# A change to a kernel

A Trainium2 kernel in Tile for eight cores. Each change is traced through the code before it is run; then its result is given, and at the end why.

## The inputs

From the reference program:

~~~python
kernel_name = 'mk_prb_d1_jaxref_r8_1775c2'
~~~

The reference program's inputs, by name, type and shape, before any split over the cores:

~~~text
L0_attn_hidden_states: bfloat16 [8, 256, 128]
L0_attn_Wq: bfloat16 [128, 128]
L0_attn_Wf: bfloat16 [128, 128]
L0_attn_Wi: bfloat16 [128, 128]
L0_attn_g_weight: bfloat16 [128]
L0_attn_Wo: bfloat16 [128, 128]
L0_ffn_centroids: bfloat16 [8, 128]
L0_ffn_Wp: bfloat16 [128, 128]
L0_ffn_bp: bfloat16 [128]
L0_ffn_W1: bfloat16 [8, 128, 512]
L0_ffn_b1: bfloat16 [8, 512]
L0_ffn_W2: bfloat16 [8, 512, 128]
L0_ffn_b2: bfloat16 [8, 128]
~~~

## The kernel

This version passes the check below.

~~~python
import concourse.bass as bass
import concourse.tile as tile
from concourse import mybir
from concourse.libnrt import (
    PhysicalAddress,
    get_dma_mask_from_physical,
    logical_to_physical_core_id,
)
F32 = mybir.dt.float32
F16 = mybir.dt.float16
BF16 = mybir.dt.bfloat16
U32 = mybir.dt.uint32
ALU = mybir.AluOpType
ACT = mybir.ActivationFunctionType
ENG = mybir.EngineType
H = 8
DK = 16
D = 128
T = 256
E = 8
F = 512
NTOK = 11
def input_shard_spec():
    return {"L0_attn_hidden_states": (("core_a", "core_b", "hbm"), None, None)}
def kernel(tc: tile.TileContext, ins: dict, outs: list) -> None:
    nc = tc.nc
    out = outs[0]
    x_d = ins["L0_attn_hidden_states"]
    V, S, P, PE, SP = nc.vector, nc.scalar, nc.gpsimd, nc.tensor, nc.sync
    with (
        tc.sbuf_pool(name="const", bufs=1) as cp,
        tc.sbuf_pool(name="work", bufs=1) as wp,
        tc.psum_pool(name="ph", bufs=2) as php,
        tc.psum_pool(name="py", bufs=2) as pyp,
        tc.psum_pool(name="pd", bufs=3) as pdp,
        tc.psum_pool(name="po", bufs=1) as pop,
        tc.manual_schedule(engines={ENG.PE, ENG.Activation, ENG.DVE, ENG.Pool, ENG.SP}),
    ):
        x = cp.tile([128, 2, D], BF16, name="x")
        wf = cp.tile([D, D], BF16, name="wf")
        wq = cp.tile([D, D], BF16, name="wq")
        wi = cp.tile([D, D], BF16, name="wi")
        wo = cp.tile([D, D], BF16, name="wo")
        wpj = cp.tile([D, D], BF16, name="wpj")
        gw = cp.tile([D, 1], BF16, name="gw")
        bp = cp.tile([D, 1], BF16, name="bp")
        cen = cp.tile([128, D], BF16, name="cen")
        otk = cp.tile([128, 2, H, DK], BF16, name="otk")
        b1c = cp.tile([128, E, 4], BF16, name="b1c")
        b2 = cp.tile([128, 2, D], BF16, name="b2")
        w1 = cp.tile([D, E, F], BF16, name="w1")
        w2 = cp.tile([128, E, 4, D], BF16, name="w2")
        land = cp.tile([128, 8, 2 * D], BF16, name="land")
        onesf = cp.tile([128, 128], F32, name="onesf")
        onesb = cp.tile([128, 1], BF16, name="onesb")
        identf = cp.tile([128, 128], F32, name="identf")
        identb = cp.tile([128, 128], BF16, name="identb")
        iden16 = cp.tile([128, 128], F16, name="iden16")
        bo = cp.tile([128, H], BF16, name="bo")
        bow = cp.tile([128, H, DK], BF16, name="bow")
        zb = cp.tile([128, 144], BF16, name="zb")
        pwn = cp.tile([128, 2], F32, name="pwn")
        pwh = cp.tile([128, 4], F32, name="pwh")
        epst = cp.tile([128, 1], F32, name="epst")
        iot = cp.tile([128, E], U32, name="iot")
        xT = cp.tile([D, T + 1], F16, name="xT")
        dx = cp.tile([D, T], F16, name="dx")
        wie = cp.tile([D, DK, H, DK], BF16, name="wie")
        dum = cp.tile([128, 512], BF16, name="dum")
        scr = cp.tile([128, 2], F32, name="scr")
        combp = wp.tile([128, 128], F32, name="combp")
        w1v = ins["L0_ffn_W1"].rearrange("e d f -> d e f")
        w2v = ins["L0_ffn_W2"].rearrange("e (p j) d -> p e j d", j=4)
        SP.dma_start(out=x[:], in_=x_d[0].rearrange("(p i) d -> p i d", i=2))
        V.memset(cen[:].bitcast(U32), 0)
        S.dma_start(out=cen[0:E, :], in_=ins["L0_ffn_centroids"][:, :])
        SP.dma_start(out=wi[:], in_=ins["L0_attn_Wi"][:, :])
        S.dma_start(out=wf[:], in_=ins["L0_attn_Wf"][:, :])
        V.memset(dum[:].bitcast(U32), 0)
        V.memset(epst[:], 1e-5)
        V.memset(xT[:, 0:1], 0.0)
        V.memset(land[:].bitcast(F32), 0.0)
        V.memset(onesb[:], 1.0)
        SP.dma_start(out=wpj[:], in_=ins["L0_ffn_Wp"][:, :])
        SP.dma_start(out=wq[:], in_=ins["L0_attn_Wq"][:, :])
        SP.dma_start(out=bp[:], in_=ins["L0_ffn_bp"][:].rearrange("(p o) -> p o", o=1))
        SP.dma_start(out=b1c[:], in_=ins["L0_ffn_b1"].rearrange("e (p j) -> p e j", j=4))
        SP.dma_start(out=w1[:, 0:1], in_=w1v[:, 0:1])
        SP.dma_start(out=w2[:, 0:1], in_=w2v[:, 0:1])
        SP.dma_start(out=w1[:, 1:3], in_=w1v[:, 1:3])
        SP.dma_start(out=w2[:, 1:3], in_=w2v[:, 1:3])
        SP.dma_start(out=w1[:, 3:5], in_=w1v[:, 3:5])
        SP.dma_start(out=w2[:, 3:5], in_=w2v[:, 3:5])
        SP.dma_start(out=gw[:], in_=ins["L0_attn_g_weight"][:].rearrange("(p o) -> p o", o=1))
        SP.dma_start(out=w1[:, 5:8], in_=w1v[:, 5:8])
        SP.dma_start(out=wo[:], in_=ins["L0_attn_Wo"][:, :])
        SP.dma_start(out=w2[:, 5:8], in_=w2v[:, 5:8])
        P.memset(onesf[:], 1.0)
        P.affine_select(out=identf[:], in_=onesf[:], pattern=[[-1, 128]], compare_op=ALU.is_equal,
                        fill=0.0, base=0, channel_multiplier=1)
        P.tensor_copy(iden16[:], identf[:])
        P.tensor_copy(identb[:], identf[:])
        P.memset(pwn[:], -0.5)
        P.memset(pwh[:], 0.5)
        P.memset(zb[:], 0.0)
        P.memset(bo[:], 0.125)
        P.affine_select(out=bo[:], in_=bo[:], pattern=[[-DK, H]], compare_op=ALU.is_ge,
                        fill=0.0, base=0, channel_multiplier=1)
        P.affine_select(out=bo[:], in_=bo[:], pattern=[[DK, H]], compare_op=ALU.is_ge,
                        fill=0.0, base=DK - 1, channel_multiplier=-1)
        P.iota(iot[:], pattern=[[1, E]], base=0, channel_multiplier=0)
        P.memset(b2[:].bitcast(U32), 0)
        P.memset(combp[:], 0.0)
        P.memset(otk[:], 0.0)
        for i in range(2):
            SP.dma_start(out=b2[8 * i : 8 * i + 8, i], in_=ins["L0_ffn_b2"][:, :])
        S.activation(scr[:, 0:1], epst[:], ACT.Sqrt)
        warm = php.tile([128, 512], F32, name="warm", tag="h")
        for _ in range(8):
            PE.matmul(warm[:], lhsT=dum[:, 0:128], rhs=dum[:], start=True, stop=True)
        cj = wp.tile([128, D], F16, name="cj")
        cs = wp.tile([128, 1], F32, name="cs")
        cm_ = wp.tile([128, 1], F32, name="cm_")
        ci = wp.tile([128, 1], F32, name="ci")
        csq = wp.tile([128, D], BF16, name="csq")
        wiv = wi[:].rearrange("d (h j) -> d j h", j=DK)
        def widen(c, eng):
            dst = wie[:, 4 * c : 4 * c + 4]
            src = wiv[:, 4 * c : 4 * c + 4].unsqueeze(3).to_broadcast([D, 4, H, DK])
            eng.tensor_copy(dst, src)
        st = wp.tile([128, 2, 6], F32, name="st")
        mv = wp.tile([128, 2, 2], F32, name="mv")
        for i in range(2):
            V.bn_stats(out=st[:, i], in_=x[:, i])
        for i in range(2):
            V.bn_aggr(out=mv[:, i], in_=st[:, i])
        V.scalar_tensor_tensor(csq[:], in0=cen[:], scalar=1.0, in1=cen[:], op0=ALU.mult, op1=ALU.mult,
                               accum_out=cs[:])
        P.tensor_scalar(cm_[:], cs[:], 1e-14, None, op0=ALU.max)
        P.tensor_tensor(ci[:], cm_[:], pwn[:, 0:1], op=ALU.pow)
        P.tensor_scalar(ci[:], ci[:], 0.95, 1.0, op0=ALU.mult, op1=ALU.min)
        widen(0, P)
        P.tensor_scalar(cj[:], cen[:], ci[:], None, op0=ALU.mult)
        widen(1, P)
        P.tensor_copy(zb[:, 15:143:DK], bo[:])
        P.tensor_copy(bow[:], bo[:].unsqueeze(2).to_broadcast([128, H, DK]))
        sd = wp.tile([128, 2], F32, name="sd")
        rstd = wp.tile([128, 2], F32, name="rstd")
        S.activation(sd[:], mv[:, :, 1], ACT.Sqrt, bias=epst[:])
        S.activation(scr[:, 1:2], epst[:], ACT.Gelu)
        V.reciprocal(rstd[:], sd[:])
        xn = wp.tile([128, 2, D], F16, name="xn")
        for i in range(2):
            V.tensor_scalar(xn[:, i], x[:, i], mv[:, i, 0:1], rstd[:, i : i + 1],
                            op0=ALU.subtract, op1=ALU.mult)
        xtp = [pop.tile([D, 128], F16, name="xtp0", tag="o"), pyp.tile([D, 128], F16, name="xtp1", tag="y")]
        for i in range(2):
            PE.transpose(xtp[i][:], xn[:, i], iden16[:])
        rps = pdp.tile([128, 3, 16], F32, name="rps", tag="d")
        PE.matmul(rps[:, 2, 0:8], lhsT=cs[:].to_broadcast([128, 128]), rhs=identf[:, 0:8], start=True, stop=True)
        xTt = xT[:, 1 : T + 1]
        V.tensor_copy(xT[:, 1 : T + 1 : 2], xtp[0][:])
        S.activation(xT[:, 2 : T + 1 : 2], xtp[1][:], ACT.Copy)
        fps = pdp.tile([128, T], F32, name="fps", tag="d")
        PE.matmul(fps[:], lhsT=wf[:], rhs=xTt, start=True, stop=True)
        V.tensor_tensor(dx[:], xT[:, 0:T], xTt, op=ALU.subtract)
        xp = pyp.tile([D, T], F32, name="xp", tag="y")
        PE.matmul(xp[:], lhsT=wpj[:], rhs=xTt, start=True, stop=True)
        qps = pyp.tile([128, T], F32, name="qps", tag="y")
        PE.matmul(qps[:], lhsT=wq[:], rhs=xTt, start=True, stop=True)
        tf = wp.tile([128, T], F32, name="tf")
        a = wp.tile([128, T], F32, name="a")
        tq = wp.tile([128, T], F32, name="tq")
        q = wp.tile([128, T], BF16, name="q")
        bpf = wp.tile([D, 1], F32, name="bpf")
        xps = wp.tile([D, T], F16, name="xps")
        xpq = wp.tile([D, T], BF16, name="xpq")
        dtiles = {}
        def dpair(j2):
            dps = pdp.tile([128, 2, T], F32, name="dps", tag="d")
            for jj in range(2):
                PE.matmul(dps[:, jj], lhsT=wie[:, 2 * j2 + jj].rearrange("d h k -> d (h k)"), rhs=dx[:],
                          start=True, stop=True)
            dtiles[j2] = dps
        us = wp.tile([128, DK, T], BF16, name="us")
        qus = wp.tile([128, DK, T], BF16, name="qus")
        def scan(j):
            V.tensor_tensor_scan(us[:, j], dtiles[j // 2][:, j % 2], a[:], 0.0, op0=ALU.add, op1=ALU.mult)
        def qmul(j, eng, n=1):
            if n == 1:
                eng.tensor_tensor(qus[:, j], us[:, j], q[:], op=ALU.mult)
            else:
                eng.tensor_tensor(qus[:, j : j + n], us[:, j : j + n],
                                  q[:].unsqueeze(1).to_broadcast([128, n, T]), op=ALU.mult)
        hps_of = {}
        hs = wp.tile([128, 2 * E, 2, T], BF16, name="hs")
        def mm1(n):
            e, h2 = divmod(n, 2)
            hps = php.tile([128, 2, T], F32, name="hps", tag="h")
            for k in range(2):
                j = 2 * h2 + k
                PE.matmul(hps[:, k], lhsT=w1[:, e, j::4], rhs=xTt, start=True, stop=True)
            hps_of[n] = hps
        def gelu(n):
            e, h2 = divmod(n, 2)
            for k in range(2):
                S.activation(hs[:, n, k], hps_of[n][:, k], ACT.Gelu,
                             bias=b1f[:, e, 2 * h2 + k : 2 * h2 + k + 1])
        yps = {}
        def mm2(n):
            e, h2 = divmod(n, 2)
            g = e // 2
            if n % 4 == 0:
                yps[g] = pyp.tile([128, 2, 2, D], F32, name="yps", tag="y")
            for i in range(2):
                for k in range(2):
                    PE.matmul(yps[g][:, e % 2, i], lhsT=hs[:, n, k, i::2], rhs=w2[:, e, 2 * h2 + k],
                              start=(n % 4 == 0 and i == 0 and k == 0),
                              stop=(n % 4 == 3 and i == 1 and k == 1), skip_group_check=True)
        def red(j):
            if j < NTOK:
                for i in range(2):
                    PE.matmul(otok[:, i, :, j], lhsT=qus[:, j, i::2], rhs=bo[:], start=True, stop=True)
            else:
                for i in range(2):
                    PE.matmul(ops[i][:], lhsT=zb[:, 15 - j : 143 - j], rhs=qus[:, j, i::2], start=False,
                              stop=(j == DK - 1), skip_group_check=True)
        yc = wp.tile([128, E // 2, 2, 2, D], BF16, name="yc")
        def combine(g, eng, e2s=(0, 1)):
            if eng is S:
                for e2 in e2s:
                    for i in range(2):
                        S.activation(yc[:, g, e2, i], yps[g][:, e2, i], ACT.Copy,
                                     scale=comb[:, i, 2 * g + e2 : 2 * g + e2 + 1])
            else:
                lo, n = e2s[0], len(e2s)
                eng.tensor_tensor(yc[:, g, lo : lo + n], yps[g][:, lo : lo + n],
                                  comb[:, :, 2 * g + lo : 2 * g + lo + n].rearrange("p i e -> p e i").unsqueeze(3)
                                  .to_broadcast([128, n, 2, D]), op=ALU.mult)
        def gather(g):
            for e2 in range(2):
                PE.matmul(rest_ps, lhsT=identb[:],
                          rhs=yc[:, g, e2].rearrange("p i d -> p (i d)"), start=False,
                          stop=(g == 3 and e2 == 1), skip_group_check=True)
        rt = wp.tile([128, 2, 9], F32, name="rt")
        ss = wp.tile([128, 2], F32, name="ss")
        sm = wp.tile([128, 2], F32, name="sm")
        xn2 = wp.tile([128, 2], F32, name="xn2")
        cn2 = wp.tile([128, E], F32, name="cn2")
        omc = wp.tile([128, E], F32, name="omc")
        base = wp.tile([128, 2, E], F32, name="base")
        df = wp.tile([128, 2, E], F32, name="df")
        dn = wp.tile([128, 2, E], F32, name="dn")
        na = wp.tile([128, 2, E], F32, name="na")
        mx = wp.tile([128, 2, 8], F32, name="mx")
        mi = wp.tile([128, 2, 8], U32, name="mi")
        ar = wp.tile([128, 2, 2], F32, name="ar")
        zm = wp.tile([128, 2, 2], F32, name="zm")
        z = wp.tile([128, 2, 2], F32, name="z")
        rc = wp.tile([128, 2], F32, name="rc")
        tw = wp.tile([128, 2, 2], F32, name="tw")
        cm = wp.tile([128, 2, 2, E], F32, name="cm")
        comb = combp[:, 0:16].rearrange("p (i e) -> p i e", i=2)
        cT = wp.tile([D, E], F16, name="cT")
        b1f = wp.tile([128, E, 4], F32, name="b1f")
        gwf = wp.tile([D, 1], F32, name="gwf")
        wog = wp.tile([D, D], BF16, name="wog")
        qv = wp.tile([128, T], BF16, name="qv")
        S.activation(bpf[:], bp[:], ACT.Copy)
        S.activation(tf[:], fps[:], ACT.Tanh, scale=0.5)
        S.activation(xps[:], xp[:], ACT.Identity, bias=bpf[:])
        S.activation(xpq[:], xp[:], ACT.Square, bias=bpf[:])
        V.tensor_scalar(cn2[:], rps[:, 2, 0:8], 0.9025, None, op0=ALU.min)
        V.tensor_scalar(omc[:], rps[:, 2, 0:8], 0.9025, 1.0, op0=ALU.min, op1=ALU.subtract)
        V.tensor_copy(b1f[:], b1c[:])
        V.tensor_scalar(a[:], tf[:], 0.5, 0.5, op0=ALU.mult, op1=ALU.add)
        dpair(0)
        mm1(0)
        ctp = pdp.tile([D, 128], F16, name="ctp", tag="d")
        PE.transpose(ctp[:], cj[:], iden16[:])
        S.activation(cT[:], ctp[:, 0:E], ACT.Copy)
        S.activation(tq[:], qps[:], ACT.Tanh, scale=0.5)
        for i in range(2):
            PE.matmul(rps[:, i, 0:1], lhsT=xpq[:, i::2], rhs=onesb[:], start=True, stop=True)
        for i in range(2):
            PE.matmul(rps[:, i, 1:9], lhsT=xps[:, i::2], rhs=cT[:], start=True, stop=True)
        mm1(1)
        dpair(1)
        scan(0)
        gelu(0)
        V.tensor_scalar(ss[:], rps[:, 0:2, 0], 1e-14, None, op0=ALU.max)
        V.tensor_scalar(xn2[:], rps[:, 0:2, 0], 0.9025, None, op0=ALU.min)
        V.tensor_copy(rt[:, :, 0:8], rps[:, 0:2, 1:9])
        widen(2, P)
        P.tensor_tensor(sm[:], ss[:], pwn[:], op=ALU.pow)
        P.tensor_scalar(sm[:], sm[:], -1.9, -2.0, op0=ALU.mult, op1=ALU.max)
        P.tensor_tensor(df[:], rt[:, :, 0:8], sm[:].unsqueeze(2).to_broadcast([128, 2, E]), op=ALU.mult)
        scan(1)
        gelu(1)
        V.scalar_tensor_tensor(dn[:], in0=xn2[:].unsqueeze(2).to_broadcast([128, 2, E]), scalar=1.0,
                               in1=omc[:].unsqueeze(1).to_broadcast([128, 2, E]), op0=ALU.subtract, op1=ALU.mult)
        V.tensor_tensor(base[:], xn2[:].unsqueeze(2).to_broadcast([128, 2, E]),
                        cn2[:].unsqueeze(1).to_broadcast([128, 2, E]), op=ALU.add)
        V.tensor_scalar(dn[:], dn[:], 1e-7, None, op0=ALU.add)
        V.reciprocal(dn[:], dn[:])
        P.tensor_tensor(df[:], df[:], base[:], op=ALU.add)
        P.tensor_tensor(df[:], df[:], dn[:], op=ALU.mult)
        P.tensor_scalar(na[:], df[:], 5e-8, -2.0, op0=ALU.max, op1=ALU.mult)
        widen(3, P)
        mm1(2)
        scan(2)
        V.scalar_tensor_tensor(q[:], in0=tq[:], scalar=1.0, in1=qps[:], op0=ALU.add, op1=ALU.mult)
        gelu(2)
        for i in range(2):
            V.max(out=mx[:, i], in_=na[:, i])
        V.scalar_tensor_tensor(zm[:], in0=mx[:, :, 0:2], scalar=-2.0, in1=mx[:, :, 0:2], op0=ALU.add, op1=ALU.mult)
        P.tensor_scalar(ar[:], mx[:, :, 0:2], -1.0, 1.0, op0=ALU.mult, op1=ALU.add)
        P.tensor_tensor(z[:], zm[:], pwh[:].rearrange("p (a b) -> p a b", a=2), op=ALU.pow)
        dpair(2)
        mm1(3)
        mm2(0)
        scan(3)
        gelu(3)
        mm1(4)
        vq = pop.tile([128, 2, T], F32, name="vq", tag="o")
        PE.matmul(vq[:, 0], lhsT=wi[:], rhs=xTt, start=True, stop=True)
        PE.matmul(vq[:, 1], lhsT=bow[:].rearrange("p h k -> p (h k)"), rhs=q[:], start=True, stop=True)
        vsb = wp.tile([128, T], F32, name="vsb")
        mm2(1)
        scan(4)
        P.tensor_tensor(z[:], z[:], ar[:], op=ALU.add)
        S.activation(vsb[:], vq[:, 0], ACT.Copy)
        gelu(4)
        V.reciprocal(rc[:], z[:, :, 1])
        V.max_index(out=mi[:, 0], in_max=mx[:, 0], in_values=na[:, 0])
        V.tensor_tensor(rc[:], rc[:], z[:, :, 0], op=ALU.mult)
        V.max_index(out=mi[:, 1], in_max=mx[:, 1], in_values=na[:, 1])
        V.tensor_scalar(tw[:, :, 0], rc[:], 1.0, None, op0=ALU.add)
        V.tensor_tensor(cm[:], iot[:].unsqueeze(1).unsqueeze(1).to_broadcast([128, 2, 2, E]),
                        mi[:, :, 0:2].unsqueeze(3).to_broadcast([128, 2, 2, E]), op=ALU.is_equal)
        V.reciprocal(tw[:, :, 0], tw[:, :, 0])
        for j in range(4):
            qmul(j, P)
        dpair(3)
        mm1(5)
        mm2(2)
        scan(5)
        V.tensor_tensor(qv[:], vq[:, 1], vsb[:], op=ALU.mult)
        V.tensor_tensor(tw[:, :, 1], rc[:], tw[:, :, 0], op=ALU.mult)
        P.tensor_copy(gwf[:], gw[:])
        gelu(5)
        mm1(6)
        mm2(3)
        scan(6)
        V.tensor_tensor(cm[:], cm[:], tw[:].unsqueeze(3).to_broadcast([128, 2, 2, E]), op=ALU.mult)
        gelu(6)
        for j in range(4, 7):
            qmul(j, P)
        dpair(4)
        mm1(7)
        mm2(4)
        scan(7)
        V.tensor_tensor(comb, cm[:, :, 0], cm[:, :, 1], op=ALU.add)
        qmul(7, P)
        gelu(7)
        mm1(8)
        otok = pop.tile([128, 2, H, DK], F32, name="otok", tag="o")
        mm2(5)
        red(0)
        combine(0, V)
        scan(8)
        qmul(8, P)
        gelu(8)
        dpair(5)
        mm1(9)
        mm2(6)
        red(1)
        scan(9)
        qmul(9, P)
        gelu(9)
        mm1(10)
        mm2(7)
        cbp = pdp.tile([128, 128], F32, name="cbp", tag="d")
        PE.transpose(cbp[:], combp[:], identf[:])
        cbT = wp.tile([128, 128], BF16, name="cbT")
        combine(1, V)
        scan(10)
        qmul(10, P)
        gelu(10)
        S.activation(cbT[:], cbp[:], ACT.Copy)
        mm1(11)
        mm2(8)
        red(2)
        scan(11)
        qmul(11, P)
        gelu(11)
        S.activation(wog[:], wo[:], ACT.Copy, scale=gwf[:])
        mm1(12)
        mm2(9)
        red(3)
        gelu(12)
        mm1(13)
        dpair(6)
        scan(12)
        qmul(12, P)
        mm2(10)
        red(4)
        scan(13)
        qmul(13, P)
        gelu(13)
        mm1(14)
        rest_t = pdp.tile([128, T], F32, name="rest_ps", tag="d")
        rest_ps = rest_t[:]
        PE.matmul(rest_ps, lhsT=identb[:], rhs=x[:].rearrange("p i d -> p (i d)"),
                  start=True, stop=False, skip_group_check=True)
        for i in range(2):
            PE.matmul(rest_ps[:, 128 * i : 128 * i + 128], lhsT=cbT[:], rhs=b2[:, i], start=False, stop=False,
                      skip_group_check=True)
        gather(0)
        gelu(14)
        mm1(15)
        dpair(7)
        mm2(11)
        red(5)
        red(6)
        gather(1)
        scan(14)
        gelu(15)
        mm2(12)
        red(7)
        mm2(13)
        red(8)
        red(9)
        mm2(14)
        red(10)
        S.activation(otk[:, :, :, 0:NTOK], otok[:, :, :, 0:NTOK], ACT.Copy)
        combine(2, S)
        scan(15)
        qmul(14, V)
        qmul(15, V)
        mm2(15)
        ops = [pdp.tile([128, 128], F32, name="ops0", tag="d"), php.tile([128, 128], F32, name="ops1", tag="h")]
        for i in range(2):
            PE.matmul(ops[i][:], lhsT=identb[:], rhs=qv[:, i::2], start=True, stop=False, skip_group_check=True)
        for i in range(2):
            PE.matmul(ops[i][:], lhsT=otk[:, i].rearrange("p h j -> p (h j)"), rhs=identb[:],
                      start=False, stop=False, skip_group_check=True)
        for j in range(NTOK, DK):
            red(j)
        gather(2)
        combine(3, V)
        osb = wp.tile([128, 2, 128], BF16, name="osb")
        osq = wp.tile([128, 2, 128], BF16, name="osq")
        S.activation(osq[:, 1], ops[1][:], ACT.Square)
        V.tensor_copy(osb[:, 1], ops[1][:])
        S.activation(osq[:, 0], ops[0][:], ACT.Square)
        V.tensor_copy(osb[:, 0], ops[0][:])
        os2 = php.tile([128, 2], F32, name="os2", tag="h")
        for i in (1, 0):
            PE.matmul(os2[:, i : i + 1], lhsT=osq[:, i], rhs=onesb[:], start=True, stop=True)
        gather(3)
        aps = pdp.tile([128, 2, D], F32, name="aps", tag="d")
        for i in (1, 0):
            PE.matmul(aps[:, i], lhsT=osb[:, i], rhs=wog[:], start=True, stop=True)
        var = wp.tile([128, 2], F32, name="var")
        rs = wp.tile([128, 2], F32, name="rs")
        S.activation(var[:], os2[:], ACT.Identity, scale=1.0 / D, bias=epst[:])
        P.tensor_tensor(rs[:], var[:], pwn[:], op=ALU.pow)
        rest = wp.tile([128, T], F32, name="rest")
        S.activation(rest[:], rest_ps, ACT.Copy)
        mine = wp.tile([128, 2, D], BF16, name="mine")
        for i in range(2):
            V.scalar_tensor_tensor(mine[:, i], in0=aps[:, i], scalar=rs[:, i : i + 1],
                                   in1=rest[:, D * i : D * i + D], op0=ALU.mult, op1=ALU.add)
        outv = out.rearrange("r (p i) d -> p r (i d)", i=2)
        mine_f = mine[:].rearrange("p i d -> p (i d)")
        SP.dma_start(out=outv[:, 0], in_=mine_f)
        with tc.collective(replica_groups=[list(range(8))], shared_outs=[land[:]], sems=1) as cc:
            for arm in tc.SwitchCoreId([mybir.EngineType.Pool]):
                rank = arm.logical % 8
                base = arm.logical - rank
                root = logical_to_physical_core_id(base, arm.node_id_4, trn_type="TRN2")
                phys = int(arm) % 128
                if rank == 0:
                    total = 0
                    for r in range(1, 8):
                        src = logical_to_physical_core_id(base + r, arm.node_id_4, trn_type="TRN2")
                        total += bin(get_dma_mask_from_physical(src, root)).count("1")
                    cc.wait_entry_barrier(synchronizes=[land[:]])
                    cc.wait_inc(cc.sems[0], total, acquire=[land[:]])
                else:
                    pa = PhysicalAddress.from_phys(root, node_id=arm.node_id_4)
                    cc.remote_dma(land[:, rank, :], mine_f, remote_sem=cc.sems[0], pid=pa.pnc,
                                  routing_id=pa.rid, dma_engine_mask=get_dma_mask_from_physical(phys, root))
        SP.dma_start(out=outv[:, 1:8], in_=land[:, 1:8])
~~~

## The check

Each version is built for the chip and then run in the instruction-level simulator with its race detector on. The run must end, and the outputs must be finite and agree with the reference within bounds. A version can fail by a data race, a semaphore race, a deadlock, NaN or inf, wrong values, a read of memory that it has not written, or a refusal by the build. The simulator fills memory that was never written with NaN and refuses most reads of bytes that still belong to an earlier tile. Tile gives a tile its slot at its first write; tiles of one tag take their slots in the order in which the code first writes them, while other ready work may be reordered; a deadlock over slots is found when the kernel is built.

## Change 1, to the kernel above

~~~diff
--- before.py
+++ after.py
@@ -331,6 +331,7 @@
         P.tensor_tensor(z[:], z[:], ar[:], op=ALU.add)
         S.activation(vsb[:], vq[:, 0], ACT.Copy)
         gelu(4)
+        V.tensor_tensor(qv[:], vq[:, 1], vsb[:], op=ALU.mult)
         V.reciprocal(rc[:], z[:, :, 1])
         V.max_index(out=mi[:, 0], in_max=mx[:, 0], in_values=na[:, 0])
         V.tensor_tensor(rc[:], rc[:], z[:, :, 0], op=ALU.mult)
@@ -345,7 +346,6 @@
         mm1(5)
         mm2(2)
         scan(5)
-        V.tensor_tensor(qv[:], vq[:, 1], vsb[:], op=ALU.mult)
         V.tensor_tensor(tw[:, :, 1], rc[:], tw[:, :, 0], op=ALU.mult)
         P.tensor_copy(gwf[:], gw[:])
         gelu(5)
@@ -421,31 +421,30 @@
         mm1(15)
         dpair(7)
         mm2(11)
-        red(5)
-        red(6)
+        for j in range(5, 9):
+            red(j)
         gather(1)
         scan(14)
         gelu(15)
         mm2(12)
-        red(7)
+        red(9)
+        red(10)
         mm2(13)
-        red(8)
-        red(9)
-        mm2(14)
-        red(10)
         S.activation(otk[:, :, :, 0:NTOK], otok[:, :, :, 0:NTOK], ACT.Copy)
         combine(2, S)
         scan(15)
         qmul(14, V)
         qmul(15, V)
-        mm2(15)
         ops = [pdp.tile([128, 128], F32, name="ops0", tag="d"), php.tile([128, 128], F32, name="ops1", tag="h")]
         for i in range(2):
             PE.matmul(ops[i][:], lhsT=identb[:], rhs=qv[:, i::2], start=True, stop=False, skip_group_check=True)
+        mm2(14)
+        red(11)
         for i in range(2):
             PE.matmul(ops[i][:], lhsT=otk[:, i].rearrange("p h j -> p (h j)"), rhs=identb[:],
                       start=False, stop=False, skip_group_check=True)
-        for j in range(NTOK, DK):
+        mm2(15)
+        for j in range(12, DK):
             red(j)
         gather(2)
         combine(3, V)
~~~

### Trace

**Step 1. Hunks.**
Hunk 1 and 2: the `qv` multiply moves on the Vector queue from after `scan(5)` to just after `gelu(4)` and before `reciprocal(rc)`. It touches `qv`, `vsb` and PSUM tile `vq` (tag "o").
Hunk 3: `red(5)` to `red(8)` now follow `mm2(11)`. `red(9)` and `red(10)` follow `mm2(12)`, and `mm2(13)` follows them. `mm2(14)`, `red(11)` and `mm2(15)` go in among the `ops` matmuls. `range(NTOK, DK)` becomes `range(12, DK)`. It touches `otok` ("o"), `ops` ("d", "h"), `yps[3]` ("y"), `qus`, `hs` and `otk`.

**Step 2. Operands of the moved `qv`.**
It reads `vq[:, 1]`, written by `PE.matmul(vq[:, 1], ... rhs=q[:])`, and `vsb`, written by `S.activation(vsb[:], vq[:, 0], ACT.Copy)`. Both are still printed earlier than the new place. `q` is written after `scan(2)`, and `bow` long before. One input is PSUM and one is SBUF, so the limit of one PSUM tensor input per Vector instruction holds.

**Step 3. Does ScalarE's read of `vq` collide with VectorE's?**
`vq` is 2 × 256 × 4 = 2048 bytes, one bank. The Trainium skill's PSUM page says that even two reads by different engines on one bank and quadrant collide. Here `qv` consumes `vsb`, which is the output of the ScalarE read, so the dependency puts the Vector read after it. The two PE writes precede both readers by data.

**Step 4. Can the earlier `qv` wait form a cycle?**
Vector waits for `vsb`. Scalar reaches it after `gelu(3)`, which needs `mm1(3)`. PE reaches `vq` after `mm2(0)` (needs `gelu(0)`) and `mm1(4)` (its "h" slot needs `gelu(2)`). The `vq` slot needs only the copy out of `xtp0`. None of these waits for a Vector instruction behind `qv`. Pool's `z` add needs `ar` and the earlier `pow`, whose Vector inputs are also ahead. The chain ends.

**Step 5. Coverage of the indices.**
`red`: 0 to 4 unchanged, then 5,6,7,8, then 9,10, then 11, then 12,13,14,15; each once.
`mm2`: 11, 12, 13, 14, 15, each once and in order. `yps[3]` is started at n=12 and its stop flag comes at n=15.

**Step 6. Are `qus` slices ready for the earlier `red`s?**
`red(8)` needs `qmul(8, P)`, `red(9)` `qmul(9, P)`, `red(10)` `qmul(10, P)`, `red(11)` `qmul(11, P)`. All are printed before `mm1(12)`. `red(12)` and `red(13)` use Pool results already issued; `red(14)` and `red(15)` use `qmul(14, V)` and `qmul(15, V)`, printed before `ops`.

**Step 7. Does the `otk` copy see all eleven columns?**
`red(10)` precedes `mm2(13)` and the copy of `0:NTOK`, so columns 0 to 10 are written. Each `red` with j below 11 uses `start=True`; that clears bits over the bank, not data, and no column is accumulated again. Columns 11 to 15 of `otk` hold the Pool memset's zeros.

**Step 8. Is `red(11)` legal before the `otk` matmuls?**
`red(11)` takes the `else` branch: `ops[i]`, `start=False`. Both `ops` banks were opened over all 128 columns by the `qv` matmuls with `start=True`, printed just before `mm2(14)`. The tensor-engine page says matmuls complete in program order, so bits are set and `red(11)` adds. The `otk` matmuls also have `start=False`. The last, `red(15)`, carries `stop`. `mm2(14)` and `mm2(15)` write `yps[3]`, another bank. The sum changes only in its order of addition.

**Step 9. Slots.**
"d" in first-write order: `dps6`, `rest`, `dps7`, `ops0`, `aps`. `ops0` waits for `dps6`, released by `scan(13)`, issued earlier; `aps` waits for `dps7`, released by `scan(15)`.
"h": `ops1` waits for `hps` 14, read by `gelu(14)`; `os2` for 15, read by `gelu(15)`. Neither `gelu` waits for `mm2(14)` or `mm2(15)`, so placing those after `ops` closes no loop.
"y": `yps[3]` at `mm2(12)` waits for `combine(1, V)`.

**Step 10. Later readers.**
`combine(2, S)` reads `yps[2]`, finished at `mm2(11)`. `combine(3, V)` is printed after `mm2(15)`, so it reads a complete `yps[3]`. `gather(2)` waits for Scalar, whose queue needs `red(10)` and `mm2(11)`, both ahead on PE. The final collective is untouched.

**Step 11. Weighing.**
No place leads to a fault. The riskiest new access is `red(11)` adding into `ops` ahead of the `otk` matmuls; it is closed by the `start=True` matmul with `rhs=qv[:, i::2]` printed before it. The forecast is a pass.

Verdict before the run: it passes the check (chance of passing: 95 in 100).

### Result

The version passed the check.

## Why change 1 passed

A near version read memory that it had not written, or went out of bounds:

~~~text
concourse.bass_interp.WorkerFailure: Worker process crashed during simulation: 1 (exit code 1), 2 (exit code 1), 3 (exit code 1), 4 (exit code 1), 5 (exit code 1), 6 (exit code 1), 7 (exit code 1), 8 (exit code 1)
Worker 1 raised RuntimeError: Attempt to read data for sbuf tensor vsb_355 (id: 83) accessed memory that's uninitialized
(The other workers' errors are in this exception's `raised`, and on stderr.)
~~~

From that version to this one:

~~~diff
--- before.py
+++ after.py
@@ -329,8 +329,8 @@
         mm2(1)
         scan(4)
-        V.tensor_tensor(qv[:], vq[:, 1], vsb[:], op=ALU.mult)
         P.tensor_tensor(z[:], z[:], ar[:], op=ALU.add)
         S.activation(vsb[:], vq[:, 0], ACT.Copy)
         gelu(4)
+        V.tensor_tensor(qv[:], vq[:, 1], vsb[:], op=ALU.mult)
         V.reciprocal(rc[:], z[:, :, 1])
         V.max_index(out=mi[:, 0], in_max=mx[:, 0], in_values=na[:, 0])
~~~

The new place of `V.tensor_tensor(qv[:], vq[:, 1], vsb[:], op=ALU.mult)` could most easily have broken the kernel. `vsb` has one writer, `S.activation(vsb[:], vq[:, 0], ACT.Copy)`. In the passing version that line is printed first, then `gelu(4)`, then the multiply, so the multiply has an earlier write to depend on and waits for it.

The near version prints the multiply ahead of `S.activation(vsb[:], ...)`. Nothing has written `vsb` by then, and a later write can only be ordered after the read. Its run stopped with "Attempt to read data for sbuf tensor vsb_355" and "uninitialized". The message names the tensor, not the instruction. The multiply is the only reader of `vsb`, and the two versions differ only in its place.

The deciding rule comes from the code and the message: a read is ordered only after writes already issued. In hunk 3, `red(11)` is safe because the `rhs=qv[:, i::2]` matmuls with `start=True` open both `ops` banks before it; the simulator pass covers this, and a chip was not run.

The trace in hindsight. Step 2 decided it: "Both are still printed earlier than the new place" is what the near version lacks, and step 3 adds that `qv` consumes `vsb`. The last step ranks `red(11)` as riskiest; the near run shows the `vsb` order was the sharper edge, though step 2 had closed it. The recount agrees: `vq` is 2048 bytes, `red` covers 0 to 15 once each, and `mm2(11)` to `mm2(15)` run once in order. One sentence is inexact: the end of step 3 says that both PE writes precede both readers "by data", but the write of `vq[:, 1]` passes no data to ScalarE's read of `vq[:, 0]`. That pair is ordered because Tile serializes two engines on one bank of a tile in the order the code writes them, so the conclusion stands. The pass settles the slot order of step 9 for the build and simulator only.

To carry over. When a consumer is moved earlier in a Tile kernel, find every writer of each operand whose value it needs and check that the writer's line still stands above the consumer's new place.
